# A change to a kernel

A Trainium2 kernel in raw Bass. Each change is traced through the code before it is run; then its result is given, and at the end why.

## The inputs

From the reference program:

~~~python
kernel_name = 'mk_seq_postln_d1_jaxref_r8_30e129'
~~~

The reference program's inputs, by name, type and shape:

~~~text
L0_attn_x: float32 [16, 512, 128]
L0_attn_w_qkv: float32 [128, 384]
L0_attn_b_qkv: float32 [384]
L0_attn_w_proj: float32 [128, 128]
L0_attn_b_proj: float32 [128]
L0_ffn_attn_nw: float32 [128]
L0_ffn_attn_nb: float32 [128]
L0_ffn_wg: float32 [128, 8]
L0_ffn_inter_w: float32 [8, 128, 512]
L0_ffn_inter_b: float32 [8, 512]
L0_ffn_output_w: float32 [8, 512, 128]
L0_ffn_output_b: float32 [8, 128]
L0_ffn_res_inter_w: float32 [128, 512]
L0_ffn_res_inter_b: float32 [512]
L0_ffn_res_output_w: float32 [512, 128]
L0_ffn_res_output_b: float32 [128]
L0_ffn_res_coef: float32 [128, 2]
~~~

## The kernel

This version passes the check below. Parts that the changes do not touch are left out, as marked.

~~~python
from contextlib import ExitStack
import concourse.bass as bass
from concourse import mybir
F32 = mybir.dt.float32
F32R = mybir.dt.float32r
BF16 = mybir.dt.bfloat16
U32 = mybir.dt.uint32
ALU = mybir.AluOpType
ACT = mybir.ActivationFunctionType
AX = mybir.AxisListType
P = 128
LN_EPS = 1e-5
GATE_LN_EPS = 1e-12
def build(nc, x_tok, x_T, w_attn, b_proj, small, inter_w, output_w, res_w, res_out_w, res_out_b, consts, tokens,
          out):
    NB, T, D = x_tok.shape
    J = T // P
    E, _, I = inter_w.shape
    IC = I // P
    S = NB * T
    CAP = max(4, -(-S // E))
    TPE = CAP // T
    NG = E + 2
    assert D == P and J == 4 and TPE == 2 and NB % 2 == 0
    RW = D + 4
    RING = 6
# ... lines 27 to 29 left out
    def moments(ve, stats, mom, var, steps, done):
        ve.tensor_reduce(mom[:, :, 0:2], stats[:].rearrange("p j (h f) -> p j f h", h=2)[:, :, 1:3], AX.X, ALU.add)\
            .then_inc(steps, 1)
        ve.tensor_tensor(mom[:, :, 2], stats[:, :, 1], stats[:, :, 4], ALU.subtract).then_inc(steps, 1)
        ve.wait_ge(steps, done + 2)
        ve.scalar_tensor_tensor(var[:], mom[:, :, 2], 0.25, mom[:, :, 2], ALU.mult, ALU.mult).then_inc(steps, 1)
        ve.wait_ge(steps, done + 3)
        ve.scalar_tensor_tensor(var[:], mom[:, :, 1], 1.0 / D, var[:], ALU.mult, ALU.add).then_inc(steps, 1)
    with ExitStack() as ctx:
        def sb(name, shape, dt=F32):
            return ctx.enter_context(nc.sbuf_tensor(name, shape, dt))
        def sem(name):
            return ctx.enter_context(nc.semaphore(name))
# ... lines 43 to 56 left out
        ones_pair = sb("ones_pair", [P, P], F32R)
        bias_pair = sb("bias_pair", [P, J, D], F32R)
# ... lines 59 to 68 left out
        res_out = sb("res_out", [P, IC, D])
        ident = cst[:, 0:P]
        desc = cst[:, 2 * P:2 * P + J * E].rearrange("p (j e) -> p j e", j=J)
        rows = sb("rows", [P, NB, J, RW])
        kept_T = sb("kept_T", [P, NB, T])
        slot_all = sb("slot_all", [P, NB, J], U32)
        coef_all = sb("coef_all", [P, NB, J, 4])
        psum = [ctx.enter_context(nc.psum_tensor(f"bank{i}", [P, 512], F32)) for i in range(8)]
        slot_ready = sem("slot_ready")
        scattered = [sem(f"scattered{i}") for i in range(2)]
        moe_zeroed = sem("moe_zeroed")
# ... lines 80 to 88 left out
        NT = E * TPE
# ... lines 90 to 95 left out
        xL = sb("xL", [P, 2, T], F32R)
        h2 = sb("h2", [P, 2, IC, T])
        r_early = sb("r_early", [P, 2, T])
        xH_ready = sem("xH_ready")
        xL_ready = sem("xL_ready")
# ... lines 101 to 107 stand in the diff
                eng.wait_ge(s, n)
        EARLY = 2
        assert NB > 4 + EARLY and NB % 4 == 0
        def res_high(act, b, u):
            wait(act, in2_done, IC * (b - 1))
            act.activation(xH[:, u], kept_T[:, b], ACT.Copy).then_inc(xH_ready, 1)
        def res_low(ve, b, u):
            ve.wait_ge(xH_ready, b + 1)
            wait(ve, in2_done, IC * (b - 1))
            ve.tensor_tensor(xL[:, u], kept_T[:, b], xH[:, u].bitcast(F32), ALU.subtract).then_inc(xL_ready, 1)
        def res_up(pe, b, u, c):
            if c == 0:
                pe.wait_ge(xL_ready, b + 1)
            wait(pe, h2_ready, IC * (b - 1) + c + 1)
# ... lines 122 to 125 left out
        def res_gelu(act, b, u, c):
            act.wait_ge(in2_done, IC * b + c + 1)
            wait(act, out2_done, b - 1)
            act.activation(h2[:, u, c], psum[c][:], ACT.Gelu_apprx_tanh, bias=res_bias[:, c:c + 1])\
                .then_inc(h2_ready, 1)
        def res_down(pe, b, u, k, j):
            if j == 0:
                if not isinstance(b, int) or b >= 4 + EARLY:
                    pe.wait_ge(y1_ready, J * (b - 3))
                pe.matmul(psum[4 + k][:], ones_pair[:], bias_pair[:].rearrange("p j d -> p (j d)"),
                          start=True, stop=False, skip_group_check=True)
            R = psum[4 + k][:, j * D:(j + 1) * D]
            for c in range(IC):
                if j == 0:
# ... lines 140 to 146 stand in the diff
            act.activation(r_early[:, b], psum[4 + b][:], ACT.Copy).then_inc(r_kept, 1)
        def load_weights(sp, e, w):
            wait(sp, wiL_ready, e - 1)
            sp.dma_start(wi_in[:, w], inter_v[:, bass.ds(e, 1)]).then_inc(wi_loaded[w], 16)
            wait(sp, woL_ready, e - 1)
            sp.dma_start(wo_in[:, w:w + 1], output_v[:, bass.ds(e, 1)]).then_inc(wo_loaded[w], 16)
# ... lines 153 to 156 left out
        def scatter(po, b, u):
            po.wait_ge(slot_ready, b + 1)
            for j in range(J):
                po.indirect_dma_start(out=slots_dram,
                                      out_offset=bass.IndirectOffsetOnAxis(ap=slot_all[:, b, j:j + 1], axis=0),
                                      in_=rows[:, b, j], in_offset=None, bounds_check=S - 1,
                                      oob_is_err=False).then_inc(scattered[u], 16)
        def attention():
# ... lines 165 to 213 left out
            proj_done = sem("proj_done")
            rinv_ready = sem("rinv_ready")
            r1_ready = sem("r1_ready")
            stats_ready = sem("stats_ready")
            mom_step = sem("mom_step")
# ... lines 219 to 225 stand in the diff
            logit_done = sem("logit_done")
            gate_step = sem("gate_step")
            mask_ready = sem("mask_ready")
            gex_ready = sem("gex_ready")
            rank_done = sem("rank_done")
# ... lines 231 to 235 left out
            def real(b):
                return not isinstance(b, int) or 0 <= b < NB
            def schedule(eng, step):
                for i in range(NB + LAST):
                    step(i, i % 2)
            def sync(sp):
                def load_xt(b, u):
                    wait(sp, xtL_ready, b - 1)
                    sp.dma_start(xt_in[:, u], x_T[:, bass.ds(b * T, T)]).then_inc(xt_loaded[u], 16)
                def load_x(b, u):
                    wait(sp, xb_ready, b - 1)
                    wait(sp, pv_done, b - 1)
                    sp.dma_start(x_in[:, u].rearrange("p j d -> p (j d)"),
                                 x_tok.rearrange("b (p j) d -> p b (j d)", j=J)[:, bass.ds(b, 1)])\
# ... lines 250 to 259 left out
                def step(i, u):
                    v = 1 - u
                    if real(i + 3):
                        load_xt(i + 3, v)
                    if real(i + 1):
                        load_x(i + 1, v)
                    if i < 2:
                        sp.wait_ge(empty_set, 3)
                        for q in (2 * i, 2 * i + 1):
                            sp.dma_start(slots_z[q], empty_t[:].rearrange("p (a j) d -> p a (j d)", a=1)
                                         .broadcast_to([P, S // (4 * P * J), J * RW])).then_inc(emptied, 16)
                    if 4 <= i < 8:
                        sp.dma_start(moe_z[i - 4], zero_t[:].rearrange("p (a n) -> p a n", a=1)
                                     .broadcast_to([P, S // (4 * P * J), J * D])).then_inc(moe_zeroed, 16)
                schedule(sp, step)
# ... lines 275 to 280 left out
            def tensor(pe):
# ... lines 282 to 298 left out
                def values(b, u, blocks):
# ... lines 300 to 303 left out
                    for k in blocks:
                        mm = pe.matmul(psum[6][:], x_in[:, u, k], probT[:, u, k], start=(k == 0), stop=(k == J - 1))
                    if blocks[-1] == J - 1:
                        mm.then_inc(pv_done, 1)
                def rank(b, u):
                    pe.wait_ge(mask_ready, b + 1)
                    pe.wait_ge(gate_step, GS * b + 1)
                    R = psum[7][:, 0:J * E].rearrange("p (j e) -> p j e", j=J)
                    for k in range(J):
                        pe.matmul(R, upper_b[:], maskb[:, u, k:k + 1, :].broadcast_to([P, J, E]),
                                  start=(k == 0), stop=False, skip_group_check=True)
                        pe.matmul(R, ones_b[:], tsum[:, u, k:k + 1, :].broadcast_to([P, J, E]),
                                  start=False, stop=False, skip_group_check=True)
                    for k in range(J - 1):
                        mm = pe.matmul(R[:, k + 1:J], ident_b[:],
                                       maskb[:, u, k:k + 1, :].broadcast_to([P, J - 1 - k, E]),
                                       start=False, stop=(k == J - 2), skip_group_check=True)
                    mm.then_inc(rank_done, 1)
# ... lines 322 to 327 left out
                def turn_xn(b, u):
                    pe.wait_ge(xn_ready, J * (b + 1))
                    wait(pe, slot_step, SS * (b - 1) + 1)
                    for j in range(J):
                        mm = pe.transpose(psum[7][:, j * P:(j + 1) * P], rows[:, b, j, 0:D], ident)
                    mm.then_inc(xnT_done, 1)
                def turn_probs(b, u, blocks):
                    for j in blocks:
                        pe.wait_ge(prob_ready, J * b + j + 1)
                        wait(pe, probT_ready, J * b + j - 1)
                        for k in range(J):
                            mm = pe.transpose(psum[4 + j % 2][:, k * P:(k + 1) * P],
                                              prob[:, j, k * P:(k + 1) * P], ident)
                        mm.then_inc(t_done, 1)
                def out_proj(b, u):
                    pe.wait_ge(oT_ready, b + 1)
                    for j in range(J):
                        mm = pe.matmul(psum[6][:, j * D:(j + 1) * D], oT[:, j * P:(j + 1) * P], w_vp[:],
                                       start=True, stop=True)
                    mm.then_inc(proj_done, 1)
                def logits(b, u):
                    pe.wait_ge(xnT_ready, b + 1)
                    for j in range(J):
                        mm = pe.matmul(psum[7][:, j * NG:(j + 1) * NG], kept_T[:, b, j * P:(j + 1) * P], gc_w[:],
                                       start=True, stop=True)
                    mm.then_inc(logit_done, 1)
# ... lines 354 to 357 left out
                def step(i, u):
                    v = 1 - u
                    if real(i):
                        scores(i, u)
                    if real(i - 1):
                        values(i - 1, v, range(J))
                    if isinstance(i, int) and i == NB + 1:
                        pe.wait_ge(res_loaded, 16)
                        pe.wait_ge(prep_w, 11)
                        pe.wait_ge(probT_ready, J * NB)
                        for c in range(IC):
                            res_down(pe, 0, 0, 0, c)
                    if real(i + 1):
                        project(i + 1, v)
                    if real(i - 3):
                        rank(i - 3, v)
                    if real(i - 1):
                        out_proj(i - 1, v)
                    if real(i - 2):
                        turn_xn(i - 2, u)
                    if isinstance(i, int) and i == NB + 1:
                        res_up(pe, 1, 1, 0)
                    if real(i):
                        turn_probs(i, u, (0, 1))
                    if real(i - 2):
                        logits(i - 2, u)
                    if real(i):
                        turn_probs(i, u, (2, 3))
                    if isinstance(i, int) and i == NB:
                        pe.wait_ge(prob_ready, J * NB)
                        for c in range(IC):
                            res_up(pe, 0, 0, c)
                    if isinstance(i, int) and i == NB + 1:
                        for c in range(1, IC - 1):
                            res_up(pe, 1, 1, c)
                schedule(pe, step)
# ... lines 394 to 396 left out
            def scalar(act):
# ... lines 398 to 401 left out
                act.dma_start(res_out[:], res_out_w.rearrange("(c p) d -> p c d", p=P)).then_inc(res_loaded, 16)
                def x_high(b, u):
                    act.wait_ge(xt_loaded[u], (b // 2 + 1) * 16)
                    wait(act, scores_done, J * (b - 1))
                    act.activation(xtH[:, u], xt_in[:, u], ACT.Copy).then_inc(xtH_ready, 1)
# ... lines 407 to 418 left out
                def normalise(b, u):
                    act.wait_ge(nb_ready, b + 1)
                    for j in range(J):
                        act.activation(rows[:, b, j, 0:D], r1[:, u, j], ACT.Identity, bias=nb[:, u, j:j + 1],
                                       scale=rs[:, u, 0, j:j + 1]).then_inc(xn_ready, 1)
# ... lines 424 to 427 left out
                def o_copy(b, u):
                    act.wait_ge(pv_done, b + 1)
                    wait(act, proj_done, b)
                    act.activation(oT[:], psum[6][:], ACT.Copy).then_inc(oT_ready, 1)
                def xnT_copy(b, u):
                    act.wait_ge(xnT_done, b + 1)
                    act.activation(kept_T[:, b], psum[7][:], ACT.Identity, bias=ln_b, scale=ln_w).then_inc(xnT_ready, 1)
# ... lines 435 to 444 left out
                def step(i, u):
                    v = 1 - u
                    if real(i):
                        exps(i, u)
                    if isinstance(i, int) and i == NB + 1:
                        normalise(i - 2, u)
                    if real(i - 3):
                        gate_exp(i - 3, v)
                    if real(i - 2) and not (isinstance(i, int) and i == NB + 1):
                        normalise(i - 2, u)
                    if real(i + 2):
                        x_high(i + 2, u)
                    if real(i - 1):
                        o_copy(i - 1, v)
                    if real(i + 1):
                        z_high(i + 1, v)
                    if real(i - 2):
                        xnT_copy(i - 2, u)
                    if real(i):
                        for j in range(J):
                            probT_copy(i, u, j)
                    if isinstance(i, int) and NB - 1 <= i < NB - 1 + EARLY:
                        act.wait_ge(xnT_ready, i - (NB - 1) + 1)
                        res_high(act, i - (NB - 1), i - (NB - 1))
                    if isinstance(i, int) and i == NB:
                        for c in range(IC):
                            res_gelu(act, 0, 0, c)
                    if isinstance(i, int) and i == NB + 1:
                        res_keep(act, 0)
# ... lines 474 to 477 left out
            def vector(ve):
# ... lines 479 to 481 left out
                scale = float(D) ** -0.5
                ve.tensor_scalar(a_f[:], psum[0][:, 0:D], scale, None, ALU.mult).then_inc(prep, 1)
# ... lines 484 to 486 left out
                ve.tensor_tensor(aL[:], a_f[:], aH[:].bitcast(F32), ALU.subtract).then_inc(prep, 1)
                ve.wait_ge(prep_mm, 4)
                ve.tensor_scalar(c_z[:], psum[1][:, 0:1], scale, None, ALU.mult).then_inc(prep, 1)
# ... lines 490 to 497 left out
                def z_low(b, u):
                    ve.wait_ge(zH_ready, b + 1)
                    wait(ve, scores_done, J * (b - 1))
                    ve.scalar_tensor_tensor(zL[:, u], psum[0][:], c_z[:], zH[:, u].bitcast(F32),
                                            ALU.add, ALU.subtract).then_inc(zL_ready, 1)
# ... lines 503 to 512 left out
                def gate_sums(b, u):
                    ve.wait_ge(gex_ready, b + 1)
                    ve.tensor_reduce(gsum[:, 0], gex[:, u, :, 0:E], AX.X, ALU.add).then_inc(gate_step, 1)
                    ve.tensor_reduce(gsum[:, 1], gex[:, u, :, E:NG], AX.X, ALU.add).then_inc(gate_step, 1)
                    ve.wait_ge(gate_step, GS * b + 9)
                    ve.reciprocal(grec[:], gsum[:]).then_inc(gate_step, 1)
                def slots_and_coefs(b, u):
                    s0, g0 = SS * b, GS * b
                    R = psum[7][:, 0:J * E].rearrange("p (j e) -> p j e", j=J)
                    ve.wait_ge(rank_done, b + 1)
                    wait(ve, slot_step, s0)
                    ve.tensor_tensor(lsel[:], R, maskb[:, u], ALU.mult).then_inc(slot_step, 1)
                    ve.wait_ge(slot_step, s0 + 1)
                    ve.tensor_reduce(loc[:], lsel[:], AX.X, ALU.add).then_inc(slot_step, 1)
                    ve.wait_ge(gate_step, g0 + 10)
                    ve.tensor_tensor(coef_all[:, bass.ds(b, 1), :, 0:2], gex[:, u, :, E:NG], spread(grec[:, 1], 2),
                                     ALU.mult).then_inc(gate_step, 1)
# ... lines 530 to 533 left out
                    ve.tensor_tensor(cg[:, u], coefs(b, 1), grec[:, 0], ALU.mult).then_inc(gate_step, 1)
# ... lines 535 to 538 left out
                    ve.tensor_scalar(slot_all[:, b], slo[:, 1], float(S), None, ALU.add).then_inc(slot_ready, 1)
                def slot_coef(b, u):
                    ve.wait_ge(gate_step, GS * (b + 1))
                    ve.scalar_tensor_tensor(coefs(b, 2), loc[:], float(CAP), cg[:, u], ALU.is_lt, ALU.mult)\
# ... lines 543 to 547 left out
                def x_norm(b, u):
# ... lines 549 to 552 left out
                    for j in range(J):
                        ve.scalar_tensor_tensor(r1[:, u, j], psum[6][:, j * D:(j + 1) * D], rinv[:, j:j + 1],
                                                xb[:, u, j], ALU.mult, ALU.add).then_inc(r1_ready, 1)
# ... lines 556 to 563 left out
                    wait(ve, s_ready, b - 1)
                    ve.tensor_scalar(vq[:, u, 0:2],
                                     var[:].rearrange("p (a j) -> p a j", a=1).broadcast_to([P, 2, J]),
                                     1.0 + GATE_LN_EPS, GATE_LN_EPS * LN_EPS, ALU.mult, ALU.add)\
                        .then_inc(vq_ready, 1)
                    ve.tensor_scalar(vq[:, u, 2], var[:], 0.25, 0.25 * LN_EPS, ALU.mult, ALU.add)\
                        .then_inc(vq_ready, 1)
                def coefs(b, n):
                    return coef_all[:, bass.ds(b, 1), :, n]
                def spread(t, n):
                    return t.rearrange("p (j a) -> p j a", a=1).broadcast_to([P, J, n])
                def gate(b, u):
# ... lines 576 to 585 left out
                    ve.tensor_tensor(lgd[:, :, 0:E], L[:, :, 0:E], spread(gmx[:, 0], E), ALU.subtract)\
                        .then_inc(gate_step, 1)
                    after(2)
                    ve.tensor_tensor(lgd[:, :, E:NG], L[:, :, E:NG], spread(gmx[:, 1], 2), ALU.subtract)\
                        .then_inc(gate_step, 1)
                    after(3)
                    ve.scalar_tensor_tensor(cand[:], lgd[:, :, 0:E], 0.0, desc, ALU.is_ge, ALU.mult)\
# ... lines 593 to 602 left out
                    ve.tensor_tensor(tsum[:, 1 - u], tsum[:, u], maskb[:, u], ALU.add).then_inc(gate_step, 1)
# ... lines 604 to 607 left out
                ve.tensor_tensor(resL[:], res_raw[:], resH[:].bitcast(F32), ALU.subtract).then_inc(prep_w, 1)
                ve.tensor_copy(bias_hi[:], bias_raw[:]).then_inc(prep_w, 1)
                ve.wait_ge(prep_w, 4)
                ve.tensor_tensor(bias_lo[:], bias_raw[:], bias_hi[:].bitcast(F32), ALU.subtract).then_inc(prep_w, 1)
                ve.wait_ge(prep_w, 5)
                ve.tensor_scalar(bias_lo[:], bias_lo[:], cst[0:2, 1:2], None, ALU.mult).then_inc(prep_w, 1)
                ve.wait_ge(prep_w, 6)
                ve.scalar_tensor_tensor(bias_sum[:], bias_hi[:].bitcast(F32), cst[0:2, 0:1], bias_lo[:],
                                        ALU.mult, ALU.add).then_inc(prep_w, 1)
                ve.wait_ge(prep_w, 7)
                ve.wait_ge(zero_set, 1)
                ve.tensor_copy(bias_pair[:].rearrange("p j d -> p (j d)"), zero_t[:]).then_inc(prep_w, 1)
                ve.tensor_copy(ones_pair[:], zero_t[:, 0:P]).then_inc(prep_w, 1)
                ve.wait_ge(prep_w, 9)
                ve.tensor_copy(bias_pair[0:2], bias_sum[:].rearrange("p (a d) -> p a d", a=1)
                               .broadcast_to([2, J, D])).then_inc(prep_w, 1)
                ve.tensor_copy(ones_pair[0:2], ones_row[:]).then_inc(prep_w, 1)
                def step(i, u):
                    v = 1 - u
                    if real(i):
                        for j in range(J):
                            row_max(i, u, j)
                    if real(i - 2):
                        norm_bias(i - 2, u)
                    if real(i - 3):
                        gate(i - 3, v)
                    if real(i - 1):
                        row_sums(i - 1, v)
                    if real(i - 3):
                        gate_sums(i - 3, v)
                        slots_and_coefs(i - 3, v)
                    if real(i + 1):
                        z_low(i + 1, v)
                    if real(i - 3):
                        slot_coef(i - 3, v)
                    if real(i - 1):
                        x_norm(i - 1, v)
                    if isinstance(i, int) and NB - 1 <= i < NB - 1 + EARLY:
                        ve.wait_ge(xnT_ready, i - (NB - 1) + 1)
                        res_low(ve, i - (NB - 1), i - (NB - 1))
                schedule(ve, step)
                ve.wait_ge(slot_step, SS * NB)
                ve.wait_ge(gate_step, GS * NB)
            def gpsimd(po):
# ... lines 652 to 661 left out
                def x_low(b, u):
                    po.wait_ge(xtH_ready, b + 1)
                    wait(po, scores_done, J * (b - 1))
                    po.tensor_tensor(xtL[:, u], xt_in[:, u], xtH[:, u].bitcast(F32), ALU.subtract)\
                        .then_inc(xtL_ready, 1)
                def x_bias(b, u):
                    po.wait_ge(x_loaded[u], (b // 2 + 1) * 16)
                    wait(po, r1_ready, J * (b - 1))
                    po.tensor_tensor(xb[:, u], x_in[:, u],
                                     b_vp[:].rearrange("p (a d) -> p a d", a=1).broadcast_to([P, J, D]),
                                     ALU.add).then_inc(xb_ready, 1)
                def factors(b, u):
# ... lines 674 to 676 left out
                    wait(po, s_ready, b - 1)
# ... lines 678 to 681 left out
                    po.tensor_tensor(coef_all[:, bass.ds(b, 1), :, 3], rs[:, u, 1], rs[:, u, 2], ALU.mult)\
                        .then_inc(s_ready, 1)
# ... lines 684 to 686 left out
                po.tensor_copy(rows[:].rearrange("p b j d -> p (b j) d")[:, :, D:RW].bitcast(U32),
# ... lines 688 to 690 left out
                def step(i, u):
                    v = 1 - u
                    if real(i - 2):
                        factors(i - 2, u)
                    if real(i):
                        x_bias(i, u)
                    if real(i + 2):
                        x_low(i + 2, u)
                    if real(i - 3):
                        if isinstance(i, int) and i == 3:
                            po.wait_ge(emptied, 64)
                            po.wait_ge(tok_set, 1)
                        scatter(po, i - 3, v)
                schedule(po, step)
                po.wait_ge(s_ready, NB)
            return sync, tensor, scalar, vector, gpsimd
        def experts():
# ... lines 708 to 711 left out
            sL_ready = sem("sL_ready")
            in_done = sem("in_done")
            h_ready = sem("h_ready")
            hH_ready = sem("hH_ready")
            hL_ready = sem("hL_ready")
# ... lines 717 to 723 stand in the diff
                return not isinstance(e, int) or e < E
            def schedule(eng, step):
                for t in range(NT + 2):
                    step(t, t // 2, t % 4)
            def sync(sp):
                def step(t, e, k):
                    if real(t + 2):
                        load_tile(sp, t + 2, k % 2)
                    if k % 2 == 1 and more(e + 2):
                        load_weights(sp, e + 2, k // 2)
                schedule(sp, step)
            def tensor(pe):
                def turn(t, k):
                    pe.wait_ge(s_loaded[k % 2], (t // 2 + 1) * 16)
                    wait(pe, sT_ready, t)
                    for j in range(J):
                        mm = pe.transpose(psum[6][:, j * P:(j + 1) * P], s_in[:, t % RING, j, 0:D], ident)
                    mm.then_inc(sT_done, 1)
# ... lines 742 to 759 left out
                    pe.matmul(psum[4][:], woH[:, w, c], hL[:, k % 2, c], start=False, stop=(c == IC - 1))\
                        .then_inc(down_done, 1)
                def back(t):
                    pe.wait_ge(eT_ready, t + 1)
                    wait(pe, e_ready, t)
# ... lines 765 to 770 stand in the diff
                        turn(t + 1, (k + 1) % 4)
                    for c in range(IC):
                        if real(t):
                            up(t, e, k, c)
                        if isinstance(t, int) and t == NT:
                            pe.wait_ge(h_ready, IC * (NT - 1) + c + 1)
                            res_up(pe, EARLY, EARLY % 2, c)
                        if real(t - 1):
                            down(t - 1, e if k % 2 else e - 1, (k - 1) % 4, c)
                        if c == 1 and real(t - 2):
                            back(t - 2)
                schedule(pe, step)
            def scalar(act):
                def s_norm(t, u):
                    act.wait_ge(sT_done, t + 1)
                    wait(act, sL_ready, t)
                    act.activation(s_f[:], psum[6][:], ACT.Identity, bias=ln_b, scale=ln_w).then_inc(sT_ready, 1)
# ... lines 788 to 796 left out
                def e_copy(t, u):
                    act.wait_ge(back_done, t + 1)
                    wait(act, e_stored[u], (t // 2) * 16 * J)
                    act.activation(e_out[:, u].rearrange("p j d -> p (j d)"), psum[5][:], ACT.Copy)\
                        .then_inc(e_ready, 1)
                def in_high(e, w):
                    act.wait_ge(wi_loaded[w], (e // 2 + 1) * 16)
                    wait(act, in_done, IC * TPE * (e - 1))
                    act.activation(wiH[:, w], wi_in[:, w], ACT.Copy).then_inc(wiH_ready, 1)
                def out_high(e, w):
# ... lines 807 to 815 stand in the diff
                    if isinstance(t, int) and t == NT - 1:
                        res_high(act, EARLY, EARLY % 2)
                    if real(t):
                        gelu(t, e, k, 0)
                        if k % 2 == 0 and more(e + 1):
                            in_high(e + 1, 1 - k // 2)
                        if k % 2 == 1 and more(e + 1):
                            out_high(e + 1, 1 - k // 2)
                        gelu(t, e, k, 1)
                    if isinstance(t, int) and t == NT:
                        for c in range(2):
                            res_gelu(act, EARLY, EARLY % 2, c)
                    if real(t - 2):
                        e_copy(t - 2, k % 2)
                    if real(t):
                        gelu(t, e, k, 2)
                        gelu(t, e, k, 3)
                    if isinstance(t, int) and t == NT:
                        res_high(act, EARLY + 1, (EARLY + 1) % 2)
                        for c in range(2, IC):
                            res_gelu(act, EARLY, EARLY % 2, c)
                    if real(t - 1):
                        e_bias(t - 1)
                schedule(act, step)
            def gpsimd(po):
                def give_back(t, u):
                    po.wait_ge(e_ready, t + 1)
                    for j in range(J):
                        po.indirect_dma_start(
                            out=moe_dram,
                            out_offset=bass.IndirectOffsetOnAxis(
# ... lines 847 to 849 left out
                po.wait_ge(moe_zeroed, 64)
                def step(t, e, k):
                    if real(t - 2):
                        give_back(t - 2, k % 2)
                schedule(po, step)
            def vector(ve):
                def prepare(e, w):
                    ve.wait_ge(wiH_ready, e + 1)
                    wait(ve, in_done, IC * TPE * (e - 1))
                    ve.tensor_tensor(wiL[:, w], wi_in[:, w], wiH[:, w].bitcast(F32), ALU.subtract)\
                        .then_inc(wiL_ready, 1)
                def prepare_out(e, w):
                    ve.wait_ge(woH_ready, e + 1)
                    wait(ve, down_done, IC * TPE * (e - 1))
                    ve.tensor_tensor(woL[:, w], wo_in[:, w], woH[:, w].bitcast(F32), ALU.subtract)\
                        .then_inc(woL_ready, 1)
                def s_split(t, u):
# ... lines 867 to 870 left out
                    ve.tensor_tensor(sL[:, u], s_f[:], sH[:, u].bitcast(F32), ALU.subtract).then_inc(sL_ready, 1)
                def h_split(t, u, c):
                    ve.wait_ge(h_ready, IC * t + c + 1)
                    wait(ve, down_done, IC * (t - 2) + c + 1)
                    ve.tensor_copy(hH[:, u, c], h[:, c]).then_inc(hH_ready, 1)
                    ve.wait_ge(hH_ready, IC * t + c + 1)
# ... lines 877 to 884 stand in the diff
                    if isinstance(t, int) and NT - 1 <= t <= NT:
                        res_low(ve, EARLY + t - (NT - 1), (EARLY + t - (NT - 1)) % 2)
                    if real(t):
                        for c in range(IC):
                            h_split(t, k % 2, c)
                            if c == 1 and k % 2 == 0 and more(e + 1):
                                prepare(e + 1, 1 - k // 2)
                            if c == 1 and k % 2 == 1 and more(e + 1):
                                prepare_out(e + 1, 1 - k // 2)
                schedule(ve, step)
            return sync, tensor, scalar, vector, gpsimd
        def residual():
            st2 = sb("st2", [P, J, 6])
            mom2 = sb("mom2", [P, J, 3])
            mean2 = sb("mean2", [P, 2, J])
            var2 = sb("var2", [P, J])
            ve2 = sb("ve2", [P, 2, J])
            rs2 = sb("rs2", [P, 2, J])
            moe_loaded = [sem(f"moe_loaded{i}") for i in range(4)]
            y0_ready = sem("y0_ready")
            y2_ready = sem("y2_ready")
            st2_ready = sem("st2_ready")
            mom2_step = sem("mom2_step")
            mean2_ready = sem("mean2_ready")
            ve2_ready = sem("ve2_ready")
            rs2_ready = sem("rs2_ready")
            res_ready = sem("res_ready")
            stored = [sem(f"stored{i}") for i in range(2)]
            moe_v = moe_dram.rearrange("(b p j) d -> p b (j d)", p=P, j=J)
# ... lines 914 to 983 stand in the diff
                        ve.bn_stats(st2[:, j], y2[:, u, j]).then_inc(st2_ready, 1)
                    ve.wait_ge(st2_ready, J * (b + 1))
                    moments(ve, st2, mom2, var2, mom2_step, MS * b)
                    ve.tensor_scalar(mean2[:, u], mom2[:, :, 0], 0.5, None, ALU.mult).then_inc(mean2_ready, 1)
# ... lines 988 to 1030 stand in the diff
        attend_sync, attend_tensor, attend_scalar, attend_vector, attend_gpsimd = attention()
        expert_sync, expert_tensor, expert_scalar, expert_vector, expert_gpsimd = experts()
        residual_sync, residual_tensor, residual_scalar, residual_vector, residual_gpsimd = residual()
        with ExitStack() as place:
            xtH = place.enter_context(nc.sbuf_tensor("xtH", [P, 2, T], F32R))
            xtL = place.enter_context(nc.sbuf_tensor("xtL", [P, 2, T], F32R))
            zH = place.enter_context(nc.sbuf_tensor("zH", [P, 2, T], F32R))
            zL = place.enter_context(nc.sbuf_tensor("zL", [P, 2, T], F32R))
            xt_in = place.enter_context(nc.sbuf_tensor("xt_in", [P, 2, T], F32))
            w_raw = place.enter_context(nc.sbuf_tensor("w_raw", [P, 4, D], F32))
            res_raw = place.enter_context(nc.sbuf_tensor("res_raw", [P, I], F32))
            probT = place.enter_context(nc.sbuf_tensor("probT", [P, 2, J, T], F32))
            prob = place.enter_context(nc.sbuf_tensor("prob", [P, J, T], F32))
            x_in = place.enter_context(nc.sbuf_tensor("x_in", [P, 2, J, D], F32))
            xb = place.enter_context(nc.sbuf_tensor("xb", [P, 2, J, D], F32))
            r1 = place.enter_context(nc.sbuf_tensor("r1", [P, 2, J, D], F32))
            oT = place.enter_context(nc.sbuf_tensor("oT", [P, T], F32))
            zero_t = place.enter_context(nc.sbuf_tensor("zero_t", [P, I], F32))
            empty_t = place.enter_context(nc.sbuf_tensor("empty_t", [P, J, RW], F32))
            bias_raw = place.enter_context(nc.sbuf_tensor("bias_raw", [2, D], F32))
            bias_hi = place.enter_context(nc.sbuf_tensor("bias_hi", [2, D], F32R))
            bias_lo = place.enter_context(nc.sbuf_tensor("bias_lo", [2, D], F32))
            bias_sum = place.enter_context(nc.sbuf_tensor("bias_sum", [2, D], F32))
            a_f = place.enter_context(nc.sbuf_tensor("a_f", [P, D], F32))
        with ExitStack() as place:
            wiH = place.enter_context(nc.sbuf_tensor("wiH", [P, 2, I], F32R))
            wiL = place.enter_context(nc.sbuf_tensor("wiL", [P, 2, I], F32R))
            woH = place.enter_context(nc.sbuf_tensor("woH", [P, 2, IC, D], F32R))
            woL = place.enter_context(nc.sbuf_tensor("woL", [P, 2, IC, D], F32R))
            sH = place.enter_context(nc.sbuf_tensor("sH", [P, 2, T], F32R))
            sL = place.enter_context(nc.sbuf_tensor("sL", [P, 2, T], F32R))
            hH = place.enter_context(nc.sbuf_tensor("hH", [P, 2, IC, T], F32R))
            hL = place.enter_context(nc.sbuf_tensor("hL", [P, 2, IC, T], F32R))
            h = place.enter_context(nc.sbuf_tensor("h", [P, IC, T], F32))
            s_f = place.enter_context(nc.sbuf_tensor("s_f", [P, T], F32))
            eT = place.enter_context(nc.sbuf_tensor("eT", [P, T], F32))
        with ExitStack() as place:
# ... lines 1068 to 1074 stand in the diff
            @block.sync
            def _(sp):
                attend_sync(sp)
                expert_sync(sp)
                residual_sync(sp)
            @block.tensor
# ... lines 1081 to 1100 left out
def kernel(**inputs):
# ... lines 1102 to 1106 left out
    NB, T, D = x.shape
    P_, J = 128, T // 128
    E, _, I = a["ffn_inter_w"].shape
# ... lines 1110 to 1138 left out
~~~

## The check

Each version is built for the chip and then run in the instruction-level simulator with its race detector on. The run must end, and the outputs must be finite and agree with the reference within bounds. A version can fail by a data race, a semaphore race, a deadlock, NaN or inf, wrong values, a read of memory that it has not written, or a refusal by the build. The simulator fills memory that was never written with NaN and refuses most reads of bytes that still belong to an earlier tile.

## Change 1, to the kernel above

~~~diff
--- before.py
+++ after.py
@@ -101,7 +101,10 @@
         in2_done = sem("in2_done")
         h2_ready = sem("h2_ready")
         out2_done = sem("out2_done")
+        last_done = sem("last_done")
         r_kept = sem("r_kept")
+        s_ready = sem("s_ready")
+        e_ready = sem("e_ready")
         y1_ready = sem("y1_ready")
         def wait(eng, s, n):
             if not isinstance(n, int) or n > 0:
@@ -140,7 +143,9 @@
                     pe.wait_ge(h2_ready, IC * b + c + 1)
                 mm = pe.matmul(R, h2[:, u, c, j * P:(j + 1) * P], res_out[:, c], start=False,
                                stop=(c == IC - 1), skip_group_check=True)
-            if j == J - 1:
+            if b == NB - 1:
+                mm.then_inc(last_done, 1)
+            elif j == J - 1:
                 mm.then_inc(out2_done, 1)
         def res_keep(act, b):
             act.wait_ge(out2_done, b + 1)
@@ -219,7 +224,6 @@
             vq_ready = sem("vq_ready")
             rs_ready = sem("rs_ready")
             nb_ready = sem("nb_ready")
-            s_ready = sem("s_ready")
             xn_ready = sem("xn_ready")
             xnT_done = sem("xnT_done")
             xnT_ready = sem("xnT_ready")
@@ -717,7 +721,6 @@
             down_done = sem("down_done")
             eT_ready = sem("eT_ready")
             back_done = sem("back_done")
-            e_ready = sem("e_ready")
             def real(t):
                 return not isinstance(t, int) or 0 <= t < NT
             def more(e):
@@ -765,6 +768,7 @@
                     for j in range(J):
                         mm = pe.transpose(psum[5][:, j * P:(j + 1) * P], eT[:, j * P:(j + 1) * P], ident)
                     mm.then_inc(back_done, 1)
+                pe.wait_ge(r_kept, EARLY)
                 turn(0, 0)
                 def step(t, e, k):
                     if real(t + 1):
@@ -807,9 +811,10 @@
                     act.wait_ge(wo_loaded[w], (e // 2 + 1) * 16)
                     wait(act, down_done, IC * TPE * (e - 1))
                     act.activation(woH[:, w], wo_in[:, w], ACT.Copy).then_inc(woH_ready, 1)
+                act.wait_ge(moe_zeroed, 64)
                 in_high(0, 0)
+                out_high(0, 0)
                 s_norm(0, 0)
-                out_high(0, 0)
                 def step(t, e, k):
                     if real(t + 1):
                         s_norm(t + 1, 1 - k % 2)
@@ -877,8 +882,8 @@
                     ve.tensor_tensor(hL[:, u, c], h[:, c], hH[:, u, c].bitcast(F32), ALU.subtract)\
                         .then_inc(hL_ready, 1)
                 prepare(0, 0)
+                prepare_out(0, 0)
                 s_split(0, 0)
-                prepare_out(0, 0)
                 def step(t, e, k):
                     if real(t + 1):
                         s_split(t + 1, 1 - k % 2)
@@ -914,70 +919,93 @@
             out_v = out.rearrange("b (p j) d -> p b (j d)", j=J)
             def real(b):
                 return not isinstance(b, int) or 0 <= b < NB
+            def ended(b):
+                return max(0, min(b - 1, 3 * (b - EARLY - 2) // 2 + 1))
             def late(b, first=EARLY):
                 return not isinstance(b, int) or first <= b < NB
-            def schedule(eng, step):
-                for b in range(EARLY, NB + 3):
-                    step(b, b % 2, b % 4)
             def tensor(pe):
                 def step(b, u, k):
+                    if b == 6:
+                        pe.wait_ge(e_ready, NT)
                     for c in range(IC):
                         if late(b, EARLY + 1):
                             res_up(pe, b, u, c)
                         if late(b - 1):
                             res_down(pe, b - 1, 1 - u, (k - 1) % 4, c)
-                schedule(pe, step)
+                for b in range(EARLY + 1, NB + 1):
+                    step(b, b % 2, b % 4)
             def scalar(act):
-                def weigh(b, u, k):
-                    act.wait_ge(moe_loaded[k], (b // 4 + 1) * 16)
+                def weigh(b, u):
                     wait(act, y1_ready, J * (b - 1))
                     for j in range(J):
-                        act.activation(y0[:, u, j], moe[:, k, j], ACT.Copy, scale=coef_all[:, b, j, 2:3])\
+                        act.activation(y0[:, u, j], rows[:, b, j, 0:D], ACT.Copy, scale=coef_all[:, b, j, 3:4])\
                             .then_inc(y0_ready, 1)
                 def step(b, u, k):
-                    if real(b - 2) and not (isinstance(b, int) and (b <= EARLY + 2 or b == NB)):
-                        weigh(b - 2, u, (k - 2) % 4)
                     for c in range(IC):
-                        if late(b, EARLY + 1):
+                        if late(b):
                             res_gelu(act, b, u, c)
-                        if c == 1 and isinstance(b, int) and b == EARLY + 2:
-                            weigh(1, 1, 1)
-                        if c == 1 and isinstance(b, int) and b == NB - 1:
-                            weigh(NB - 2, 1 - u, (k - 1) % 4)
+                        if c == 1:
+                            weigh(b - 1, 1 - u)
                     if late(b + 2):
                         res_high(act, b + 2, u)
-                    if isinstance(b, int) and b == EARLY + 1:
-                        weigh(0, 0, 0)
-                    if isinstance(b, int) and b == EARLY + 2:
-                        weigh(2, 0, 2)
-                schedule(act, step)
+                act.wait_ge(s_ready, NB)
+                for b in range(EARLY):
+                    weigh(b, b)
+                for b in range(EARLY + 1, NB + 1):
+                    step(b, b % 2, b % 4)
             def gpsimd(po):
                 def factor(b, u):
                     po.wait_ge(ve2_ready, b + 1)
                     wait(po, res_ready, J * (b - 1))
                     po.tensor_tensor(rs2[:, u], ve2[:, u], expo[:, 0:J], ALU.pow).then_inc(rs2_ready, 1)
-                def step(b, u, k):
-                    if real(b - 3):
-                        factor(b - 3, 1 - u)
-                schedule(po, step)
+                def norm(b, u):
+                    po.wait_ge(mean2_ready, b + 1)
+                    po.wait_ge(rs2_ready, b + 1)
+                    wait(po, stored[u], (b // 2) * 16)
+                    for j in range(J):
+                        po.tensor_scalar(res[:, u, j], y2[:, u, j], mean2[:, u, j:j + 1], rs2[:, u, j:j + 1],
+                                         ALU.subtract, ALU.mult).then_inc(res_ready, 1)
+                for b in range(NB):
+                    factor(b, b % 2)
+                    norm(b, b % 2)
             def vector(ve):
-                def total(b, u, k):
-                    if isinstance(b, int) and b < EARLY:
+                def first(b, k):
+                    if b < EARLY:
                         r = r_early[:, b]
+                        ve.wait_ge(r_kept, b + 1)
                     else:
                         r = psum[4 + k]
                         ve.wait_ge(out2_done, b + 1)
                     ve.wait_ge(y0_ready, J * (b + 1))
-                    wait(ve, y2_ready, J * b)
-                    for j in range(J):
-                        ve.scalar_tensor_tensor(y1[:, j], r[:, j * D:(j + 1) * D], coef_all[:, b, j, 0:1],
-                                                y0[:, u, j], ALU.mult, ALU.add).then_inc(y1_ready, 1)
+                    wait(ve, y2_ready, J * (b - 3))
+                    for j in range(J):
+                        ve.scalar_tensor_tensor(y1[:, k, j], r[:, j * D:(j + 1) * D], coef_all[:, b, j, 0:1],
+                                                y0[:, b % 2, j], ALU.mult, ALU.add).then_inc(y1_ready, 1)
+                def second(b, u, k):
+                    ve.wait_ge(moe_loaded[k], (b // 4 + 1) * 16)
                     wait(ve, res_ready, J * (b - 1))
                     for j in range(J):
                         ve.wait_ge(y1_ready, J * b + j + 1)
-                        ve.scalar_tensor_tensor(y2[:, u, j], rows[:, b, j, 0:D],
-                                                coef_all[:, b, j, 3:4], y1[:, j],
+                        ve.scalar_tensor_tensor(y2[:, u, j], moe[:, k, j], coef_all[:, b, j, 2:3], y1[:, k, j],
                                                 ALU.mult, ALU.add).then_inc(y2_ready, 1)
+                    end(b, u)
+                def last_first(b, u, k):
+                    ve.wait_ge(y0_ready, J * (b + 1))
+                    ve.wait_ge(moe_loaded[k], (b // 4 + 1) * 16)
+                    wait(ve, y2_ready, J * (b - 3))
+                    for j in range(J):
+                        ve.scalar_tensor_tensor(y1[:, k, j], moe[:, k, j], coef_all[:, b, j, 2:3], y0[:, u, j],
+                                                ALU.mult, ALU.add).then_inc(y1_ready, 1)
+                def last_second(b, u, k):
+                    wait(ve, res_ready, J * (b - 1))
+                    for j in range(J):
+                        ve.wait_ge(y1_ready, J * b + j + 1)
+                        ve.wait_ge(last_done, j + 1)
+                        ve.scalar_tensor_tensor(y2[:, u, j], psum[4 + k][:, j * D:(j + 1) * D],
+                                                coef_all[:, b, j, 0:1], y1[:, k, j],
+                                                ALU.mult, ALU.add).then_inc(y2_ready, 1)
+                    end(b, u)
+                def end(b, u):
                     wait(ve, mean2_ready, b)
                     for j in range(J):
                         ve.wait_ge(y2_ready, J * b + j + 1)
@@ -988,43 +1016,37 @@
                     ve.wait_ge(mom2_step, MS * b + MS)
                     wait(ve, rs2_ready, b - 1)
                     ve.tensor_scalar(ve2[:, u], var2[:], LN_EPS, None, ALU.add).then_inc(ve2_ready, 1)
-                def norm(b, u):
-                    ve.wait_ge(mean2_ready, b + 1)
-                    ve.wait_ge(rs2_ready, b + 1)
-                    wait(ve, stored[u], (b // 2) * 16)
-                    for j in range(J):
-                        ve.tensor_scalar(res[:, u, j], y2[:, u, j], mean2[:, u, j:j + 1], rs2[:, u, j:j + 1],
-                                         ALU.subtract, ALU.mult).then_inc(res_ready, 1)
                 def step(b, u, k):
-                    first = isinstance(b, int) and b <= EARLY + 2
-                    if isinstance(b, int) and b == NB:
-                        norm(b - 3, 1 - u)
-                    if late(b + 2) and first:
-                        res_low(ve, b + 2, u)
-                    if real(b - 2):
-                        total(b - 2, u, (k - 2) % 4)
-                    if late(b + 2) and not first:
-                        res_low(ve, b + 2, u)
-                    if real(b - 3) and not (isinstance(b, int) and b == NB):
-                        norm(b - 3, 1 - u)
-                schedule(ve, step)
+                    if late(b + 1) and b > EARLY + 1:
+                        res_low(ve, b + 1, 1 - u)
+                    if b <= NB:
+                        first(b - 2, (k - 2) % 4)
+                    if b == NB:
+                        last_first(NB - 1, 1 - u, (k - 1) % 4)
+                    for q in range(ended(b - 1), ended(b)):
+                        if q < NB - 1:
+                            second(q, q % 2, q % 4)
+                        else:
+                            last_second(q, q % 2, q % 4)
+                for b in range(EARLY):
+                    first(b, b)
+                for b in range(EARLY + 2, NB + 2):
+                    step(b, b % 2, b % 4)
             def sync(sp):
                 def load_moe(b):
-                    wait(sp, y0_ready, J * (b - 3))
+                    wait(sp, y2_ready, J * (b - 3))
                     sp.dma_start(moe[:, b % 4].rearrange("p j d -> p (j d)"), moe_v[:, b])\
                         .then_inc(moe_loaded[b % 4], 16)
                 for k in range(2):
                     sp.wait_ge(e_stored[k], 16 * J * NT // 2)
                 for b in range(4):
                     load_moe(b)
-                def step(b, u, k):
-                    if 4 <= b + 2 < NB:
-                        load_moe(b + 2)
-                    if real(b - 3):
-                        sp.wait_ge(res_ready, J * (b - 2))
-                        sp.dma_start(out_v[:, bass.ds(b - 3, 1)], res[:, 1 - u].rearrange("p j d -> p (j d)"))\
-                            .then_inc(stored[1 - u], 16)
-                schedule(sp, step)
+                for b in range(NB):
+                    if b + 4 < NB:
+                        load_moe(b + 4)
+                    sp.wait_ge(res_ready, J * (b + 1))
+                    sp.dma_start(out_v[:, b:b + 1], res[:, b % 2].rearrange("p j d -> p (j d)"))\
+                        .then_inc(stored[b % 2], 16)
                 for k in range(2):
                     sp.wait_ge(stored[k], 16 * NB // 2)
             return sync, tensor, scalar, vector, gpsimd
@@ -1068,7 +1090,7 @@
             place.enter_context(nc.sbuf_tensor("pad", [P, 6144], F32))
             moe = place.enter_context(nc.sbuf_tensor("moe", [P, 4, J, D], F32))
             y0 = place.enter_context(nc.sbuf_tensor("y0", [P, 2, J, D], F32))
-            y1 = place.enter_context(nc.sbuf_tensor("y1", [P, J, D], F32))
+            y1 = place.enter_context(nc.sbuf_tensor("y1", [P, 4, J, D], F32))
             y2 = place.enter_context(nc.sbuf_tensor("y2", [P, 2, J, D], F32))
             res = place.enter_context(nc.sbuf_tensor("res", [P, 2, J, D], F32))
         with nc.Block() as block:
~~~

### Trace

1. The hunks in order.
   - Semaphores: `last_done` added; `s_ready` and `e_ready` move to outer scope.
   - `res_down`: batch NB-1 increments `last_done` at every call.
   - The inner declarations of `s_ready` and `e_ready` go.
   - Experts tensor: `pe.wait_ge(r_kept, EARLY)` before `turn(0, 0)`.
   - Experts scalar: `act.wait_ge(moe_zeroed, 64)`; `out_high(0, 0)` precedes `s_norm`.
   - Experts vector: `prepare_out(0, 0)` precedes `s_split`.
   - Residual: new loops on all five engines. y0 takes rows*coef3, moe enters at y2 (at y1 for the last batch), and norm moves to gpsimd.
   - `y1` grows to 4 slots.

2. Sizes. Where the divisions are exact, TPE == 2 gives CAP = 1024, so NB*512/E = 1024 and E = NB/2. NB % 4 == 0 and NB > 6, so NB = 8 is the smallest case, with E = 4 and NT = 8; take IC = 4. In `ended`, `3 * (b - 4) // 2 + 1` reaches NB exactly at NB = 8. The hand runs use 8.

3. Does the third overlay still fit and stay ordered? pad ends at 24576 B, moe at 32768, y0 at 36864, y1 at 45056 (8192 B), y2 at 49152 and res at 53248. The first overlay passes 65 KiB, so the peak does not grow. The bytes fall on hH (24576-40960) and hL (40960-57344), read by PE in `down`. ACT writes y0 after its own `e_copy(7)`, which waits `back_done` 8; `back(7)` on PE waits `eT_ready` 8, and eT comes from psum[4] after the last down. DVE enters y1 only through `y0_ready`. Sync loads moe after all of `e_stored`. Ordered.

4. The early `out_high(0, 0)` writes woH[:, 0] at 8192-10240, over zH[:, 0]. The readers are `scores` on PE and `z_low` on DVE. ACT has passed `exps(7)`, and the probabilities it makes need all scores; `z_low` feeds them through `zL_ready`. h (57344-65536) covers zero_t, a source of the moe_z DMAs; the new `moe_zeroed` wait at 64 = 4*16 covers all four transfers. The Trainium skill's page on DMA says that only the full increment means the data has landed, and 64 is that full count.

5. `pe.wait_ge(r_kept, EARLY)`: `res_keep(act, 0)` is printed at i = NB+1. The second one must be in the left-out scalar tail (474 to 477), which is not shown. The new wait rests on it.

6. y1 slots and DVE order. `ended(b)` for b = 3..9: 3*(-1)//2+1 = -1 gives 0; then 1, 2, 4, 5, 7, 8. Step 4: first(2), second(0). Step 5: first(3), second(1). Step 6: first(4) needs `y2_ready` 4, already issued; then second(2), second(3). Step 7: first(5) needs 8; second(4). Step 8: first(6) needs 12, last_first(7) needs 16; second(5), second(6). Step 9: last_second(7). No self-wait here.

7. moe and y0 slots. `load_moe(b)` waits `y2_ready` 4(b-3), which is second(b-4), the last reader of slot b%4. `weigh(b)` waits `y1_ready` 4(b-1), which is first(b-2). Both match. rows is written by ACT in `normalise`; the path xn_ready, PE, xnT_done returns to ACT before the residual. coef 3 comes from gpsimd, covered by `act.wait_ge(s_ready, NB)`. The sum r*c0 + moe*c2 + rows*c3 is unchanged.

8. PSUM banks. Down(2) goes to psum[6], whose `s_norm` reads have finished. Down(4) goes to psum[4]. Down(5) at b = 6 goes to psum[5], guarded by `pe.wait_ge(e_ready, NT)` against `e_copy`. These hold.

9. Who makes xH and xL for each batch? `res_high` calls: attention i = 7, 8 gives batches 0 and 1. Experts t = NT-1 and t = NT give 2 and 3. In the old residual, `schedule` began at b = EARLY = 2 with `res_high(act, b + 2, u)`, giving 4, 5, 6, 7. The new scalar loop is `range(EARLY + 1, NB + 1)`, so b = 3 gives batch 5, b = 4 gives 6 and b = 5 gives 7. No printed call makes batch 4.

10. The same for `res_low`. Attention gives 0 and 1; experts `EARLY + t - (NT - 1)` gives 2 and 3. The old residual gave 4 at b = 2. The new line is `if late(b + 1) and b > EARLY + 1: res_low(ve, b + 1, 1 - u)` in `range(EARLY + 2, NB + 2)`, so b = 4 gives 5, b = 5 gives 6 and b = 6 gives 7. Batch 4 is absent again. Could the loops before them supply it? `for b in range(EARLY): first(b, b)` and `weigh(b, b)` do not. The experts steps on both engines are printed around these calls and show no fifth call.

11. Semaphore values. After the experts, `xH_ready` = 4 and `xL_ready` = 4.
    - PE b = 3: `res_up(3)` waits `xL_ready` 4 and passes; `in2_done` reaches 16. PE b = 4: `res_up(4)` at c = 0 waits `xL_ready` 5.
    - ACT b = 3: gelu(3), weigh(2), then `res_high(5)`, whose wait `in2_done` 16 passes; `xH_ready` becomes 5. ACT b = 4: `res_gelu(4, c=0)` waits `in2_done` 17.
    - DVE b = 4: its first instruction is in `res_low(5)`, `ve.wait_ge(xH_ready, 6)`.

12. Closing the circle. `xH_ready` 6 needs `res_high(6)` at the end of ACT step 4, behind `in2_done` 17. That needs `res_up(4)` on PE, behind `xL_ready` 5. That needs `res_low(5)` on DVE, behind `xH_ready` 6. Each engine's stream is in order, so none can skip ahead. Even without this circle, seven increments in all could never satisfy `res_up(7)`, which needs 8.

13. Other engines after that. gpsimd waits at `factor(0)` for `ve2_ready` 1, since second(0) stands behind DVE's blocked wait; sync waits for `res_ready` or `y2_ready`. Nothing resolves the stall.

14. Weighing. No race or illegal operand was found ahead of this point, and the overlay and bank orders hold. The missing batch 4 pair, from starting the ACT and DVE loops one step late, blocks every schedule on the printed lines. The forecast is a deadlock early in the residual phase, with PE, ACT and DVE waiting on each other.

Verdict before the run: it deadlocks (chance of passing: 3 in 100).

### Result

The version deadlocked.

~~~text
DeadlockException: Deadlock detected!
simulate(): machine quiescent with 6 timeline(s) still parked — deadlock:
  Core 0: DVE waits for ACT, ACT waits for PE, PE waits for DVE.
  Core 0: DVE is stuck at I-6279 (EventSemaphore, just before kernel.py:120): xH_ready (Sem116) is 5 and must be >= 6. ACT I-4124 (Activation, kernel.py:116) would add 1, but comes 12 instructions after I-4107, where ACT is stuck; 9 more instructions would add to it.
  Core 0: ACT is stuck at I-4107 (EventSemaphore, just before kernel.py:132): in2_done (Sem118) is 16 and must be >= 17. PE I-2490 (Matmult, kernel.py:128) would add 1, but comes 3 instructions after I-2487, where PE is stuck; 47 more instructions would add to it.
  Core 0: PE is stuck at I-2487 (EventSemaphore, just before kernel.py:126): xL_ready (Sem117) is 4 and must be >= 5. DVE I-6280 (TensorTensor, kernel.py:120) would add 1, but comes 1 instruction after I-6279, where DVE is stuck; 10 more instructions would add to it.
  Core 0: SP is stuck at I-216 (DMACopy, kernel.py:1038): y2_ready (Sem189) is 0 and must be >= 4. DVE I-6289 (TensorScalarPtr, kernel.py:989) would add 1, but comes 8 instructions after I-6279, where DVE is stuck; 63 more instructions would add to it.
  Core 0: PL is stuck at I-7521 (TensorTensor, kernel.py:960): ve2_ready (Sem193) is 0 and must be >= 1. DVE I-6313 (TensorScalarPtr, kernel.py:1018) would add 1, but comes 21 instructions after I-6279, where DVE is stuck; 15 more instructions would add to it.
~~~

## Trying a fix

Steps 9, 10 and 12 found it: batch 4 has no `res_high` or `res_low`. DVE wants `xH_ready` 6 at 5, ACT `in2_done` 17 at 16, PE `xL_ready` 5 at 4. The repair must supply both calls ahead of the shortened loops, whose later indices already fit.

~~~diff
--- before.py
+++ after.py
@@ -950,4 +950,5 @@
                         res_high(act, b + 2, u)
                 act.wait_ge(s_ready, NB)
+                res_high(act, EARLY + 2, EARLY % 2)
                 for b in range(EARLY):
                     weigh(b, b)
@@ -1029,4 +1030,5 @@
                         else:
                             last_second(q, q % 2, q % 4)
+                res_low(ve, EARLY + 2, EARLY % 2)
                 for b in range(EARLY):
                     first(b, b)
~~~

Both calls wait for `in2_done` 12, which batch 2 supplies, before slot 0 is rewritten. `xH_ready` and `xL_ready` reach 5 before batch 5 and end at NB, so the circle opens. No space is added. The remaining risk is a fault hidden later: `norm` on gpsimd, the `ended` order with the y1 and moe slots, or `last_second` reading a bank while PE still writes its other columns. The printed waits seem to order the slots. Chance of passing: 84 in 100.

The patched version failed with a data race.

~~~text
PsumBankConflict: PSUM bank conflict (core 0): DVE READ(bank7) and the earlier PE WRITE(bank7) both use PSUM bank 7, partitions 0-31, and nothing orders them: the earlier instruction is PE instruction #1909 and engine DVE is only synchronized with PE instructions through #1897. Two engines may not access one 2048-byte PSUM bank within the same 32-partition quadrant at the same time, reads included and whether or not their bytes overlap (here partitions 0-127 on PE and 0-127 on DVE): the bank is one single-ported RAM per partition and the hardware does not arbitrate. On trn2 the NEFF runs to completion and NRT reports TRAINIUM_NC_ERROR_TYPE_PSUM_COLLISION (NRT_EXEC_COMPLETED_WITH_ERR, code 1004), a colliding read can return corrupted data and a colliding Activation or DVE write is mostly dropped; measured for every pairing of a PE write, an Activation read or write and a DVE read or write in one block, clean across quadrants and across banks. Order the two with a semaphore wait, or put them on different banks. (neuron-cc's scheduler fences such pairs, in a pass concourse does not run;
~~~

### A second try, on top of the first

The first cause was right: the deadlock is gone, and a fault it hid now shows. The message, cut before its end, names a DVE read and a PE write of bank 7, which is `psum[4 + k]` for a last batch with k = 3. `res_down` increments `last_done` after each column, so `ve.wait_ge(last_done, j + 1)` lets DVE read column 0 while PE writes columns 1 to 3. Those are three calls of IC = 4 matmuls, the distance from #1897 to #1909. Disjoint columns still share the bank's RAM, as the Trainium skill's PSUM page explains. The change's new line in `last_second` is the fault. Other batches wait for `out2_done`, raised after the last column. The read must wait for all J increments; splitting the columns over banks would also mean remaking the bias group.

~~~diff
--- before.py
+++ after.py
@@ -1002,5 +1002,5 @@
                     for j in range(J):
                         ve.wait_ge(y1_ready, J * b + j + 1)
-                        ve.wait_ge(last_done, j + 1)
+                        ve.wait_ge(last_done, J)
                         ve.scalar_tensor_tensor(y2[:, u, j], psum[4 + k][:, j * D:(j + 1) * D],
                                                 coef_all[:, b, j, 0:1], y1[:, k, j],
~~~

PE raises `last_done` J times, and its last batch needs only `y1_ready` and `h2_ready` counts met before `last_second`, so the longer wait can be met and closes no circle. No later matmul writes that bank. The moe addition at y1 and the order of the last batch stay. What could still fail is the end of the residual phase: the final `norm`, the stores, or numerical agreement, none of which a run has yet confirmed. Chance of passing: 90 in 100.

The patched version passed the check.

The run confirms the second patch: with all J increments counted, DVE reads the last batch's bank only after PE's last write there. It also confirms the two added calls, which ran in both tries. It was not run on a chip. What is given up is the block-by-block overlap of the last batch: the J separate increments of `last_done` now serve as one release, and repeating the wait for j > 0 adds nothing.

## Why change 1 failed

Two rules decide the case. An ordered stream cannot pass a wait whose missing increment stands behind that same wait, through however many engines. Before the change the residual loops of ACT and DVE both started at `EARLY`, so `b + 2` supplied batch 4 and each batch had its pair of calls.

The second rule is the bank rule: two engines may not use one bank in the same quadrant at the same time, whichever bytes they touch. Before the change `res_down` raised only `out2_done`, and only after block J - 1, so no reader entered a bank that PE was still filling.

A chip would hang on the first fault too: the Trainium skill's page on debugging hangs lists unsatisfiable semaphore waits as a cause. On the second it would not stall. Where the read and a write meet in the bank, the run still completes but reports a collision error, and the read may return wrong data.

The trace in hindsight. The forecast of a deadlock was right, and steps 9 to 12 decided it.

Step 8 is right for the downs that it names but leaves out the last batch, for which step 14's "the overlay and bank orders hold" is false. `last_second` read `psum[4 + k][:, j * D:(j + 1) * D]` after `last_done` reached j+1, while PE could already write block j+1 of that same bank. The failing run never got there; the first try opened the circle and met it. The patched version waits for all J blocks.

The hand size was 8, but the deadlock message implies NB = 16: 48 `in2_done` increments remained, 12 batches. The shortage is the same. Step 13's open choice for sync settles as `y2_ready`. Step 5 left `r_kept` to unseen lines; the run got past it.

To carry over. When a software-pipelined loop's start or lookahead changes, list every batch its producer calls cover across all phases and match them against the consumer's waits. When an engine is released per block of a PSUM bank, check whether another engine can still read or write any part of that bank in the same quadrant.
